# Graph-attention output product moved from fp32 operands to split fp16 high/low operands, with its scaling, semaphores and schedule

A Trainium2 kernel in raw Bass, reviewed for correctness before it was run.

## The reference

~~~python
import numpy as np
import jax
import jax.numpy as jnp
def _softmax(x, axis=-1):
    return jax.nn.softmax(x, axis=axis)
def _gelu(x):
    return jax.nn.gelu(x, approximate=True)
def _silu(x):
    return jax.nn.silu(x)
def _sigmoid(x):
    return jax.nn.sigmoid(x)
def _layernorm(x, axis=-1, eps=1e-05):
    m = jnp.mean(x, axis=axis, keepdims=True)
    v = jnp.var(x, axis=axis, keepdims=True)
    return (x - m) / jnp.sqrt(v + eps)
def _scatter_add(tgt, idx, src, axis=0):
    return tgt.at[idx].add(src)
def _segment_sum(src, seg, n):
    return jax.ops.segment_sum(src, seg, n)
kernel_name = 'mk_adj_resnorm_d4_adj_r2_6814b6'
def setup_inputs(seed: int=0):
    np.random.seed(seed)
    _w = jnp.asarray
    def _rec_inputs():
        import jax
        import jax.numpy as jnp
        _gk = jax.random.key(seed)
        x = -0.0002928 + 1 * jax.random.normal(jax.random.fold_in(_gk, 1), (16, 512, 256), jnp.float32)
        _a = jax.random.bernoulli(jax.random.fold_in(_gk, 2), 0.03125, (512, 512))
        adj = _a.astype(jnp.int32)
        return (x, adj)
    x, adj = _rec_inputs()
    def _L0_gnn_setup():
        import jax, jax.numpy as jnp
        import numpy as np
        D_MODEL = 256
        NUM_HEADS = 8
        D_HEAD = D_MODEL // NUM_HEADS
        B, N = (4, 1024)
        key = jax.random.key(seed)
        ks = jax.random.split(key, 10)
        s = 1.0 / np.sqrt(D_MODEL)
        inp = {'h': jax.random.normal(ks[0], (B, N, D_MODEL), dtype=jnp.float32), 'adj': jax.random.randint(ks[1], (N, N), 0, 2, dtype=jnp.int32), 'Wq': jax.random.uniform(ks[2], (D_MODEL, D_MODEL), jnp.float32, -s, s), 'bq': jax.random.uniform(ks[3], (D_MODEL,), jnp.float32, -s, s), 'Wk': jax.random.uniform(ks[4], (D_MODEL, D_MODEL), jnp.float32, -s, s), 'bk': jax.random.uniform(ks[5], (D_MODEL,), jnp.float32, -s, s), 'Wv': jax.random.uniform(ks[6], (D_MODEL, D_MODEL), jnp.float32, -s, s), 'bv': jax.random.uniform(ks[7], (D_MODEL,), jnp.float32, -s, s), 'Wo': jax.random.uniform(ks[8], (D_MODEL, D_MODEL), jnp.float32, -s, s), 'bo': jax.random.uniform(ks[9], (D_MODEL,), jnp.float32, -s, s)}
        return inp
    _L0_gnn_all = _L0_gnn_setup()
    _L0_gnn_in = {k: v for k, v in _L0_gnn_all.items() if k in ('Wq', 'bq', 'Wk', 'bk', 'Wv', 'bv', 'Wo', 'bo')}
    del _L0_gnn_all
    def _L1_gnn_setup():
        import jax, jax.numpy as jnp
        import numpy as np
        B, K, DIN, DOUT = (32, 64, 256, 256)
        key = jax.random.key(seed)
        k1, k2, k3, k4 = jax.random.split(key, 4)
        x = jax.random.normal(k1, (B, K, DIN), dtype=jnp.float32)
        adj = jax.random.randint(k2, (K, K), 0, 2, dtype=jnp.int32)
        W = jax.random.normal(k3, (DOUT, 2 * DIN), dtype=jnp.float32) * 0.02
        b = jax.random.normal(k4, (DOUT,), dtype=jnp.float32) * 0.02
        return {'x': x, 'adj': adj, 'W': W, 'b': b}
    _L1_gnn_all = _L1_gnn_setup()
    _L1_gnn_in = {k: v for k, v in _L1_gnn_all.items() if k in ('W', 'b')}
    del _L1_gnn_all
    def _L2_gnn_setup():
        import jax, jax.numpy as jnp
        import numpy as np
        B, N, D = (8, 1024, 256)
        NEG_SLOPE = 0.2
        key = jax.random.key(seed)
        k1, k2, k3, k4, k5 = jax.random.split(key, 5)
        x = jax.random.normal(k1, (B, N, D), dtype=jnp.float32)
        adj = jax.random.randint(k2, (N, N), 0, 2, dtype=jnp.int32)
        adj = jnp.maximum(adj, jnp.eye(N, dtype=jnp.int32))
        W = jax.random.normal(k3, (D, D), dtype=jnp.float32) * (1.0 / np.sqrt(D))
        a_src = jax.random.normal(k4, (D,), dtype=jnp.float32) * (1.0 / np.sqrt(D))
        a_dst = jax.random.normal(k5, (D,), dtype=jnp.float32) * (1.0 / np.sqrt(D))
        return {'x': x, 'adj': adj, 'W': W, 'a_src': a_src, 'a_dst': a_dst}
    _L2_gnn_all = _L2_gnn_setup()
    _L2_gnn_in = {k: v for k, v in _L2_gnn_all.items() if k in ('W', 'a_src', 'a_dst')}
    del _L2_gnn_all
    def _L3_gnn_setup():
        import jax, jax.numpy as jnp
        import numpy as np
        B, K, DIN, DOUT = (32, 64, 256, 256)
        key = jax.random.key(seed)
        k1, k2, k3, k4 = jax.random.split(key, 4)
        x = jax.random.normal(k1, (B, K, DIN), dtype=jnp.float32)
        adj = jax.random.randint(k2, (K, K), 0, 2, dtype=jnp.int32)
        W = jax.random.normal(k3, (DOUT, 2 * DIN), dtype=jnp.float32) * 0.02
        b = jax.random.normal(k4, (DOUT,), dtype=jnp.float32) * 0.02
        return {'x': x, 'adj': adj, 'W': W, 'b': b}
    _L3_gnn_all = _L3_gnn_setup()
    _L3_gnn_in = {k: v for k, v in _L3_gnn_all.items() if k in ('W', 'b')}
    del _L3_gnn_all
    return {'x': x, 'adj': adj, 'L0_gnn_Wq': _L0_gnn_in['Wq'], 'L0_gnn_bq': _L0_gnn_in['bq'], 'L0_gnn_Wk': _L0_gnn_in['Wk'], 'L0_gnn_bk': _L0_gnn_in['bk'], 'L0_gnn_Wv': _L0_gnn_in['Wv'], 'L0_gnn_bv': _L0_gnn_in['bv'], 'L0_gnn_Wo': _L0_gnn_in['Wo'], 'L0_gnn_bo': _L0_gnn_in['bo'], 'L1_gnn_W': _L1_gnn_in['W'], 'L1_gnn_b': _L1_gnn_in['b'], 'L2_gnn_W': _L2_gnn_in['W'], 'L2_gnn_a_src': _L2_gnn_in['a_src'], 'L2_gnn_a_dst': _L2_gnn_in['a_dst'], 'L3_gnn_W': _L3_gnn_in['W'], 'L3_gnn_b': _L3_gnn_in['b']}
def reference(x, adj, L0_gnn_Wq, L0_gnn_bq, L0_gnn_Wk, L0_gnn_bk, L0_gnn_Wv, L0_gnn_bv, L0_gnn_Wo, L0_gnn_bo, L1_gnn_W, L1_gnn_b, L2_gnn_W, L2_gnn_a_src, L2_gnn_a_dst, L3_gnn_W, L3_gnn_b):
    import jax
    import jax.numpy as jnp
    def _L0_gnn_ref(h, adj, Wq, bq, Wk, bk, Wv, bv, Wo, bo):
        import jax, jax.numpy as jnp
        import numpy as np
        D_MODEL = 256
        NUM_HEADS = 8
        D_HEAD = D_MODEL // NUM_HEADS
        B, N = (4, 1024)
        b, n, _ = h.shape
        def split_heads(x):
            return x.reshape(b, n, NUM_HEADS, D_HEAD).transpose(0, 2, 1, 3)
        q = split_heads(h @ Wq.T + bq)
        k = split_heads(h @ Wk.T + bk)
        v = split_heads(h @ Wv.T + bv)
        scale = 1.0 / np.sqrt(D_HEAD)
        scores = jnp.einsum('bhqd,bhkd->bhqk', q, k) * scale
        mask = (adj == 0)[None, None, :, :]
        scores = jnp.where(mask, -jnp.inf, scores)
        attn = jax.nn.softmax(scores, axis=-1)
        out = jnp.einsum('bhqk,bhkd->bhqd', attn, v)
        out = out.transpose(0, 2, 1, 3).reshape(b, n, D_MODEL)
        return out @ Wo.T + bo
    def _L1_gnn_ref(x, adj, W, b):
        import jax, jax.numpy as jnp
        import numpy as np
        B, K, DIN, DOUT = (32, 64, 256, 256)
        Din = x.shape[-1]
        Wi, Wj = (W[:, :Din], W[:, Din:])
        mi = jnp.einsum('bkd,od->bko', x, Wi)
        mj = jnp.einsum('bkd,od->bko', x, Wj)
        a = adj.astype(x.dtype)
        deg = a.sum(axis=1)
        out = deg[None, :, None] * (mi + b) + jnp.einsum('ij,bjo->bio', a, mj)
        return out
    def _L2_gnn_ref(x, adj, W, a_src, a_dst):
        import jax, jax.numpy as jnp
        import numpy as np
        B, N, D = (8, 1024, 256)
        NEG_SLOPE = 0.2
        Wh = jnp.einsum('bnd,de->bne', x, W)
        e_src = jnp.einsum('bnd,d->bn', Wh, a_src)
        e_dst = jnp.einsum('bnd,d->bn', Wh, a_dst)
        logits = e_src[:, :, None] + e_dst[:, None, :]
        logits = jnp.where(logits >= 0, logits, NEG_SLOPE * logits)
        mask = (adj == 0)[None, :, :]
        logits = jnp.where(mask, -jnp.inf, logits)
        attn = jax.nn.softmax(logits, axis=-1)
        attn = jnp.nan_to_num(attn, nan=0.0)
        out = jnp.einsum('bnm,bmd->bnd', attn, Wh)
        return out
    def _L3_gnn_ref(x, adj, W, b):
        import jax, jax.numpy as jnp
        import numpy as np
        B, K, DIN, DOUT = (32, 64, 256, 256)
        Din = x.shape[-1]
        Wi, Wj = (W[:, :Din], W[:, Din:])
        mi = jnp.einsum('bkd,od->bko', x, Wi)
        mj = jnp.einsum('bkd,od->bko', x, Wj)
        a = adj.astype(x.dtype)
        deg = a.sum(axis=1)
        out = deg[None, :, None] * (mi + b) + jnp.einsum('ij,bjo->bio', a, mj)
        return out
    x = _layernorm(x + _L0_gnn_ref(x, adj, L0_gnn_Wq, L0_gnn_bq, L0_gnn_Wk, L0_gnn_bk, L0_gnn_Wv, L0_gnn_bv, L0_gnn_Wo, L0_gnn_bo), axis=-1)
    x = _layernorm(x + _L1_gnn_ref(x, adj, L1_gnn_W, L1_gnn_b), axis=-1)
    x = _layernorm(x + _L2_gnn_ref(x, adj, L2_gnn_W, L2_gnn_a_src, L2_gnn_a_dst), axis=-1)
    x = _layernorm(x + _L3_gnn_ref(x, adj, L3_gnn_W, L3_gnn_b), axis=-1)
    return x
_drawn_inputs = setup_inputs
def setup_inputs(seed=0):
    import zlib
    import numpy as np
    out = dict(_drawn_inputs(seed))
    spreads = {}
    factors = {'L0_gnn_bq': 27.168, 'L0_gnn_bk': 64.0}
    for name, (base, spread) in spreads.items():
        noise = np.random.default_rng([zlib.crc32(name.encode()), seed]).standard_normal(out[name].shape)
        drawn = base * np.exp(spread * noise) if base else spread * noise
        out[name] = jnp.asarray(drawn.astype(out[name].dtype))
    for name, factor in factors.items():
        out[name] = (out[name] * factor).astype(out[name].dtype)
    return out
~~~

## The kernel before

This version passed the check below.

Parts that the change does not touch are left out, as marked.

~~~python
from contextlib import ExitStack
import concourse.bass as bass
from concourse import mybir
F32 = mybir.dt.float32
F16 = mybir.dt.float16
BF16 = mybir.dt.bfloat16
I32 = mybir.dt.int32
ALU = mybir.AluOpType
ACT = mybir.ActivationFunctionType
AX = mybir.AxisListType
P = 128
SLOTS = 32
XS = 16.0
WS = 1024.0
AXS = 4.0
EPS = 1e-5
SLOPE = 0.2
FAR = -3.0e38
LAYERS = (0, 1, 2, 3)
UNIT = list(range(32))
WHEN = {
    "sync": {"load_xt": [0], "pack": [24, 25, 31, 31], "load_xr": [44], "store": [123]},
    "gpsimd": {"scale_xt": [17], "split_xt": [18], "split_qk": [22, 23, 24, 30], "shift_xr": [49],
               "split_x1": [79], "add_bias1": [80], "split_x3": [110], "add_bias3": [111],
               "rsqrt": [76, 89, 107, 120]},
    "scalar": {"exp_scores": [33 + u for u in UNIT], "evict_pt": [35 + u for u in UNIT],
               "xt_high": [17], "qk_high": [22, 23, 24, 30], "v_evict": [40, 41], "r_evict": [52, 68],
               "o_high": [55, 71], "x_high1": [79], "ax_high1": [83, 84], "t2_high": [93, 93],
               "exp_gat": [99, 99, 100, 101], "wh_evict": [97, 98], "eT_evict": [101, 102, 103, 104],
               "x_high3": [110], "ax_high3": [114, 115]},
    "vector": {"row_max": [32 + u for u in UNIT], "evict_qk": [22, 23, 24, 30], "sum_inverse": [50, 66],
               "normalise": [54, 70], "o_low": [55, 71], "add_y0": [75, 76], "mean_var0": [76], "apply0": [78],
               "evict_x1T": [81, 82], "ax_low1": [83, 84], "add_mi1": [85, 86], "add_mj1": [87, 88],
               "mean_var1": [89], "apply1": [91], "t2_low": [93, 93], "neighbour_max": [96], "logit_max": [97],
               "logits": [98, 98, 99, 99], "add_yo": [105, 107], "mean_var2": [107], "apply2": [109],
               "evict_x3T": [112, 113], "ax_low3": [114, 115], "add_mi3": [116, 117], "add_mj3": [118, 119],
               "mean_var3": [120], "apply3": [122]},
    "tensor": {"scores": [32 + u for u in UNIT], "transpose_p": [35 + u for u in UNIT],
               "times_v": [44, 45, 52, 53, 60, 61, 68, 69],
               "q": [22, 24], "k": [23, 30], "v": [40, 41], "r": [51, 67], "y0": [74, 75],
               "t1": [81, 82], "ax1": [83, 84], "mi1": [85, 86], "mj1": [87, 88],
               "t2": [93, 93], "db": [95], "s": [96], "wh": [97, 98], "ta": [101, 102, 103, 104], "yo": [104, 106],
               "t3": [112, 113], "ax3": [114, 115], "mi3": [116, 117], "mj3": [118, 119]},
}
SIDE_STAGES = ["q", "k", "v", "r", "y0", "t1", "ax1", "mi1", "mj1", "t2", "db", "s", "wh", "ta", "yo", "t3", "ax3",
               "mi3", "mj3"]
SIDE = [(name, part, slot) for name in SIDE_STAGES for part, slot in enumerate(WHEN["tensor"][name])]
SIDE_BANKS = 3
SIDE_ORDER = sorted(SIDE, key=lambda x: (x[2] % SLOTS, -x[2]))
PLACE = {(n, k): i for i, (n, k, _) in enumerate(SIDE_ORDER)}
SLOT_OF = {(n, k): s for n, k, s in SIDE}
def build(nc, x, xT, adj, adjT, wts, w_gat, a_src, a_dst, b_col_in, b_out, b_layer, out):
    B, N, D = x.shape
    H = 8
    DH = D // H
    NT = N // P
    NC = D // P
    UNITS = H * NT
    GROUP = 8
    LAST = 3
    assert (NT, NC, DH, UNITS) == (4, 2, 32, SLOTS)
    SCORE = 1.0 / DH ** 0.5 / (XS * XS)
    HALF = N // 2
    RING = 4
    assert UNITS % RING == 0
    with ExitStack() as ctx:
        def sb(name, shape, dt):
            return ctx.enter_context(nc.sbuf_tensor(name, shape, dt))
        def sem(name):
            return ctx.enter_context(nc.semaphore(name))
        NW = len(wts)
# ... lines 72 to 74 left out
        WH = {n: w_hi[:, i] for i, n in enumerate(names)}
        WL = {n: w_lo[:, i] for i, n in enumerate(names)}
# ... lines 77 to 108 left out
        o16 = sb("o16", [P, N], F32)
        o_h = sb("o_h", [P, NC, N], F16)
        o_l = sb("o_l", [P, NC, N], F16)
        res = {L: sb(f"res{L}", [P, NT, D], F32) for L in (1, 2, 3)}
        stats = sb("stats", [P, 4, NT, 6], F32)
        mv = sb("mv", [P, 4, NT, 2], F32)
        ve = sb("ve", [P, 4, NT], F32)
        rstd = sb("rstd", [P, 4, NT], F32)
        h_ = {L: sb(f"x{L}_h", [P, NT, D], F16) for L in (1, 3)}
        l_ = {L: sb(f"x{L}_l", [P, NT, D], F16) for L in (1, 3)}
        t_ = {L: sb(f"x{L}T", [P, 2, NC, N], F16) for L in (1, 2, 3)}
        ax = {L: sb(f"ax{L}", [P, 2, NC, N], F16) for L in (1, 3)}
        wh = sb("wh", [P, NT, D], F32)
        zm = sb("zm", [P, NT, N], F32)
        zs = sb("zs", [P, 2, N], F32)
        dmax = sb("dmax", [P, NT], F32)
        scol = sb("scol", [P, NT], F32)
        mcol = sb("mcol", [P, 2, NT], F32)
        nm2 = sb("nm2", [P, NT], F32)
        e = sb("e", [P, 2, N], F32)
        esum = sb("esum", [P, NT], F32)
        esum2 = sb("esum2", [P, NT], F32)
        einv = sb("einv", [P, NT], F32)
        eT = sb("eT", [P, NT, N], F32)
        b_row = p[:, 0, :].rearrange("p (l d) -> p l d", l=2)
        wab = p[:, 1, :].rearrange("p (a c q) -> p a c q", a=2, c=NC)
        ab = v[:, 0:2, :]
        wg = v[:, 2:4, :]
        stage_w = pT[:].rearrange("p a g k q -> p (a g k q)")[:, 0:NW * NC * D].rearrange(
            "p (w c d) -> p w c d", w=NW, c=NC)
        stage_adj = zm[:].bitcast(I32)
        stage_adjT = eT[:].bitcast(I32)
        edge = z[:]
        s_ps = [ctx.enter_context(nc.psum_tensor(f"s_ps{i}", [P, N], F32)) for i in range(2)]
        pt_ps = [ctx.enter_context(nc.psum_tensor(f"pt_ps{i}", [P, N], F32)) for i in range(2)]
        o_ps = ctx.enter_context(nc.psum_tensor("o_ps", [P, N], F32))
        side_ps = [ctx.enter_context(nc.psum_tensor(f"side_ps{i}", [P, N], F32)) for i in range(SIDE_BANKS)]
        setup_pool = sem("setup_pool")
        setup_act = sem("setup_act")
        setup_dve = sem("setup_dve")
        wab_ready, w_ready, b_ready = sem("wab_ready"), sem("w_ready"), sem("b_ready")
        qk_w_loaded, w_loaded, adj_loaded, row_loaded, b_qkv_loaded = (
            sem("qk_w_loaded"), sem("w_loaded"), sem("adj_loaded"), sem("row_loaded"), sem("b_qkv_loaded"))
        empty_step, power0_ready = sem("empty_step"), sem("power0_ready")
# ... lines 153 to 165 left out
        y0_done, y0_ready = sem("y0_done"), sem("y0_ready")
        st_ready = [sem(f"st_ready{L}") for L in LAYERS]
        mv_ready = [sem(f"mv_ready{L}") for L in LAYERS]
        ve_ready = [sem(f"ve_ready{L}") for L in LAYERS]
        rstd_ready = [sem(f"rstd_ready{L}") for L in LAYERS]
        ln_ready = [sem(f"ln_ready{L}") for L in LAYERS]
        two = lambda name: {L: sem(f"{name}{L}") for L in (1, 3)}
        bias_added = two("bias_added")
        x_hi, x_lo, xT_done, xT_ready = two("x_hi"), two("x_lo"), two("xT_done"), two("xT_ready")
        ax_done, ax_hi, ax_lo = two("ax_done"), two("ax_hi"), two("ax_lo")
        mi_done, mi_ready, mj_done, mj_ready = two("mi_done"), two("mi_ready"), two("mj_done"), two("mj_ready")
        t2_done, t2_hi, t2_lo = sem("t2_done"), sem("t2_hi"), sem("t2_lo")
        db_done, zm_ready, s_col_done, scol_ready, wh_done, wh_ready = (
            sem("db_done"), sem("zm_ready"), sem("s_col_done"), sem("scol_ready"), sem("wh_done"), sem("wh_ready"))
        m_step, nm2_ready, zs_ready, lz_ready, e_ready, einv_step, einv_ready = (
            sem("m_step"), sem("nm2_ready"), sem("zs_ready"), sem("lz_ready"), sem("e_ready"), sem("einv_step"),
            sem("einv_ready"))
        ta_done, eT_ready, yo_done, y2_ready = sem("ta_done"), sem("eT_ready"), sem("yo_done"), sem("y2_ready")
        def count(per, b, k=0):
            value = per * b + k
            return max(0, value) if isinstance(value, int) else value
        def early(eng, value):
            if not isinstance(value, int):
                eng.compute_val(value)
            return value
        bank_read = {
            "q": (qk_ready, 4, lambda k: 2 * k + 1), "k": (qk_ready, 4, lambda k: 2 * k + 2),
            "v": (v_ready, 2, lambda k: k + 1), "r": (r_ready, 2, lambda k: k + 1),
            "y0": (y0_ready, 2, lambda k: k + 1),
            "t2": (t2_lo, 2, lambda k: k + 1), "db": (zm_ready, NT, lambda k: NT), "s": (scol_ready, 1, lambda k: 1),
            "wh": (wh_ready, 2, lambda k: k + 1), "ta": (eT_ready, NT, lambda k: k + 1),
            "yo": (y2_ready, NT, lambda k: 2 * k + 2),
        }
        for L in (1, 3):
            bank_read[f"t{L}"] = (xT_ready[L], 2, lambda k: k + 1)
            bank_read[f"ax{L}"] = (ax_lo[L], 2, lambda k: k + 1)
            bank_read[f"mi{L}"] = (mi_ready[L], NT, lambda k: 2 * k + 2)
            bank_read[f"mj{L}"] = (mj_ready[L], 2, lambda k: k + 1)
        def side_bank(name, part):
            return side_ps[PLACE[name, part] % SIDE_BANKS]
        def bank_free(name, part, b):
            me = PLACE[name, part]
            step, place = b + SLOT_OF[name, part] // SLOTS, me
# ... lines 209 to 238 left out
        def _(sp):
# ... lines 240 to 246 left out
            sp.dma_start(stage_adj, adj.rearrange("(t p) j -> p t j", p=P)).then_inc(adj_loaded, 16)
            sp.dma_start(stage_adjT, adjT.rearrange("(t p) j -> p t j", p=P)).then_inc(adj_loaded, 16)
            sp.dma_start(wg, w_gat.rearrange("(c p) o -> p c o", p=P)).then_inc(row_loaded, 16)
            for to, row in ((ab[:, 0, :], a_src), (ab[:, 1, :], a_dst), (bo_row[:], b_out),
# ... lines 251 to 362 left out
        def _(act):
            act.wait_ge(qk_w_loaded, 32)
            act.activation(w_hi[:, 0:2], stage_w[:, 0:2], ACT.Copy, scale=WS).then_inc(setup_act, 1)
            act.wait_ge(w_loaded, 16 * (NW - 2))
            act.activation(w_hi[:, 2:NW], stage_w[:, 2:NW], ACT.Copy, scale=WS).then_inc(setup_act, 1)
            def exp_scores(b, u):
                act.wait_ge(z_ready, count(UNITS, b, u + 1))
# ... lines 370 to 373 left out
            def evict_pt(b, u):
# ... lines 375 to 378 left out
                act.activation(pT[:, grp % 2, g, :, P * (t % 2):P * (t % 2) + P],
                               pt_ps[u % 2][:].rearrange("p (k q) -> p k q", k=NT), ACT.Copy).then_inc(pt_ready, 1)
            def xt_high(b):
                act.wait_ge(xt_scaled, count(1, b + 1))
                act.wait_ge(v_done, count(2, b))
                act.activation(xt_h[:], xt[:], ACT.Copy).then_inc(xt_hi, 1)
            def qk_high(b, n):
                act.wait_ge(qk_ready, count(4, b, n + 1))
                act.wait_ge(packed[n], count(192, b))
                act.activation(qk_h[:, n, :], qk[:, n % 2, :], ACT.Copy).then_inc(qk_hi, 1)
            def v_evict(b, i):
                act.wait_ge(v_done, count(2, b, i + 1))
                act.wait_ge(pv_done, count(4, b))
                act.activation(v[:, 2 * i:2 * i + 2, :].rearrange("p t d -> p (t d)"), side_bank("v", i)[:],
                               ACT.Copy, scale=1.0 / (XS * WS)).then_inc(v_ready, 1)
            def r_evict(b, c):
                act.wait_ge(r_done, count(NC, b, c + 1))
                act.wait_ge(o_lo, count(NC, b, c))
                act.activation(o16[:], side_bank("r", c)[:], ACT.Copy, scale=XS).then_inc(r_ready, 1)
            def o_high(b, c):
                act.wait_ge(o_ready, count(NC, b, c + 1))
                act.wait_ge(y0_done, count(2, b))
                act.wait_ge(b_ready, 1)
                act.activation(o_h[:, c, :], o16[:], ACT.Identity, bias=b_col[:, 2, c:c + 1],
                               scale=1.0).then_inc(o_hi, 1)
            def x_high(b, L):
                act.wait_ge(ln_ready[L - 1], count(NT, b + 1))
                act.wait_ge(ax_done[L], count(NC, b))
                act.activation(h_[L][:], res[L][:], ACT.Copy).then_inc(x_hi[L], 1)
            def ax_high(b, L, c):
                act.wait_ge(ax_done[L], count(NC, b, c + 1))
                act.wait_ge(mj_done[L], count(2, b))
                act.activation(ax[L][:, 0, c, :], side_bank(f"ax{L}", c)[:], ACT.Copy,
                               scale=AXS / XS).then_inc(ax_hi[L], 1)
            def t2_high(b, c):
                act.wait_ge(t2_done, count(NC, b, c + 1))
                act.wait_ge(wh_done, count(2, b))
                act.activation(t_[2][:, 0, c, :], side_bank("t2", c)[:], ACT.Copy).then_inc(t2_hi, 1)
            def wh_evict(b, i):
                act.wait_ge(wh_done, count(2, b, i + 1))
                act.wait_ge(yo_done, count(2, b))
                act.activation(wh[:, 2 * i:2 * i + 2, :].rearrange("p t d -> p (t d)"), side_bank("wh", i)[:],
                               ACT.Copy, scale=1.0 / (XS * WS)).then_inc(wh_ready, 1)
            def exp_gat(b, t):
                act.wait_ge(lz_ready, count(NT, b, t + 1))
                act.wait_ge(nm2_ready, count(1, b + 1))
                act.wait_ge(ta_done, count(NT, b, t - 1))
                act.wait_ge(einv_ready, count(1, b))
                act.activation(e[:, t % 2, :], zm[:, t, :], ACT.Exp, bias=nm2[:, t:t + 1], scale=1.0,
                               accum_out=esum[:, t:t + 1]).then_inc(e_ready, 1)
            def eT_evict(b, t):
                act.wait_ge(ta_done, count(NT, b, t + 1))
                act.wait_ge(yo_done, count(2, b))
                act.activation(eT[:, :, P * t:P * t + P],
                               side_bank("ta", t)[:].rearrange("p (k q) -> p k q", k=NT),
                               ACT.Copy).then_inc(eT_ready, 1)
            def step(j):
                at = WHEN["scalar"]
                for slot in range(SLOTS):
                    for u, b in due(j, slot, at["exp_scores"]):
                        exp_scores(b, u)
                    for u, b in due(j, slot, at["evict_pt"]):
                        evict_pt(b, u)
                    for _, b in due(j, slot, at["x_high3"]):
                        x_high(b, 3)
                    for c, b in due(j, slot, at["ax_high3"]):
                        ax_high(b, 3, c)
                    for t, b in due(j, slot, at["eT_evict"]):
                        eT_evict(b, t)
                    for t, b in due(j, slot, at["exp_gat"]):
                        exp_gat(b, t)
                    for i, b in due(j, slot, at["wh_evict"]):
                        wh_evict(b, i)
                    for c, b in due(j, slot, at["t2_high"]):
                        t2_high(b, c)
                    for c, b in due(j, slot, at["ax_high1"]):
                        ax_high(b, 1, c)
                    for _, b in due(j, slot, at["x_high1"]):
                        x_high(b, 1)
                    for c, b in due(j, slot, at["r_evict"]):
                        r_evict(b, c)
                    for c, b in due(j, slot, at["o_high"]):
                        o_high(b, c)
                    for i, b in due(j, slot, at["v_evict"]):
                        v_evict(b, i)
# ... lines 464 to 467 left out
                if isinstance(j, int) and j == 0:
                    act.wait_ge(wab_ready, 1)
                    act.activation(wab_h[:], wab, ACT.Copy, scale=WS).then_inc(setup_act, 1)
            run_steps(act, step)
        @block.vector
        def _(dve):
            dve.wait_ge(b_qkv_loaded, 16)
            dve.tensor_scalar(b_col[:], b_col[:], XS, None, ALU.mult).then_inc(b_col_ready, 1)
            dve.wait_ge(setup_act, 1)
            dve.scalar_tensor_tensor(w_lo[:, 0:2].rearrange("p w c d -> p (w c d)"),
                                     stage_w[:, 0:2].rearrange("p w c d -> p (w c d)"), WS,
                                     w_hi[:, 0:2].rearrange("p w c d -> p (w c d)"),
                                     ALU.mult, ALU.subtract).then_inc(w_ready, 1)
            dve.wait_ge(setup_act, 2)
            dve.scalar_tensor_tensor(w_lo[:, 2:NW].rearrange("p w c d -> p (w c d)"),
                                     stage_w[:, 2:NW].rearrange("p w c d -> p (w c d)"), WS,
                                     w_hi[:, 2:NW].rearrange("p w c d -> p (w c d)"),
                                     ALU.mult, ALU.subtract).then_inc(w_ready, 1)
            dve.wait_ge(adj_loaded, 32)
            dve.tensor_scalar(mask[:], stage_adj, 0.0, FAR, ALU.is_equal, ALU.mult).then_inc(mask_ready, 1)
            def setup_rest():
                dve.tensor_scalar(edge, stage_adj, 0.0, None, ALU.not_equal).then_inc(setup_dve, 1)
                dve.tensor_reduce(deg[:], stage_adj, AX.X, ALU.add).then_inc(setup_dve, 1)
                dve.tensor_copy(aT[:], stage_adjT).then_inc(setup_dve, 1)
                dve.wait_ge(setup_dve, 3)
                dve.tensor_scalar(deg_s[:], deg[:], 1.0 / WS, None, ALU.mult).then_inc(setup_dve, 1)
                dve.tensor_reduce(edges[:, 0, :], edge, AX.X, ALU.add).then_inc(empty_step, 1)
                dve.wait_ge(empty_step, 1)
                dve.reciprocal(edges[:, 1, :], edges[:, 0, :]).then_inc(empty_step, 1)
                dve.wait_ge(empty_step, 2)
                dve.tensor_scalar(power0[:], edges[:, 1, :], 0.0, -0.5, ALU.mult, ALU.add).then_inc(power0_ready, 1)
                dve.wait_ge(row_loaded, 16 * 6)
                for i in range(2):
                    for c in range(NC):
                        dve.tensor_tensor_reduce(zs[:, 0, 0:D], wg[:, c, :], ab[:, i, :], 1.0, 0.0,
                                                 ALU.mult, ALU.add, wa[:, i, c:c + 1]).then_inc(setup_dve, 1)
                        dve.wait_ge(setup_dve, 5 + 2 * i + c)
                dve.wait_ge(setup_pool, 5)
# ... lines 506 to 509 left out
                for i, L in enumerate((1, 3)):
                    for t in range(NT):
                        dve.tensor_scalar(deg_b[L][:, t, :], b_row[:, i, :], deg[:, t:t + 1], XS, ALU.mult, ALU.mult)
                dve.tensor_scalar(bo_row[:], bo_row[:], XS, None, ALU.mult).then_inc(b_ready, 1)
                dve.wait_ge(setup_act, 3)
                dve.scalar_tensor_tensor(wab_l[:].rearrange("p a c q -> p (a c q)"), p[:, 1, :], WS,
                                         wab_h[:].rearrange("p a c q -> p (a c q)"),
                                         ALU.mult, ALU.subtract).then_inc(setup_dve, 1)
            def row_max(b, u):
                t = unit(u)[0]
# ... lines 520 to 525 left out
            def evict_qk(b, n):
# ... lines 527 to 529 left out
                dve.tensor_scalar(qk[:, n % 2, :], side_bank("qk"[n % 2], n // 2)[:], 1.0 / WS,
                                  b_col[:, n % 2, n // 2:n // 2 + 1], ALU.mult, ALU.add).then_inc(qk_ready, 1)
            def sum_inverse(b, c):
                dve.wait_ge(p_ready, count(UNITS, b, UNITS // 2 * (c + 1)))
# ... lines 534 to 547 left out
            def add_y0(b, i):
# ... lines 549 to 553 left out
                dve.scalar_tensor_tensor(
                    res[1][:, 2 * i:2 * i + 2, :].rearrange("p t d -> p (t d)"), side_bank("y0", i)[:], 1.0 / WS,
                    xr[:, 2 * i:2 * i + 2, :].rearrange("p t d -> p (t d)"),
                    ALU.mult, ALU.add).then_inc(y0_ready, 1)
            def ln_stats(b, L, t, src):
                dve.bn_stats(stats[:, L, t, :], src[:, t, :]).then_inc(st_ready[L], 1)
# ... lines 560 to 565 left out
            def ln_apply(b, L, src, dst):
                dve.wait_ge(rstd_ready[L], count(1, b + 1))
                for t in range(NT):
                    dve.tensor_scalar(dst[:, t, :], src[:, t, :], mv[:, L, t, 0:1], rstd[:, L, t:t + 1],
                                      ALU.subtract, ALU.mult).then_inc(ln_ready[L], 1)
            def xT_evict(b, L, w):
                dve.wait_ge(xT_done[L], count(2, b, w + 1))
                dve.wait_ge(mi_done[L], count(2, b))
                dve.tensor_copy(t_[L][:, w].rearrange("p c n -> p (c n)"),
                                side_bank(f"t{L}", w)[:].bitcast(F16)).then_inc(xT_ready[L], 1)
            def ax_low(b, L, c):
                dve.wait_ge(ax_hi[L], count(NC, b, c + 1))
                dve.scalar_tensor_tensor(ax[L][:, 1, c, :], side_bank(f"ax{L}", c)[:], AXS / XS, ax[L][:, 0, c, :],
                                         ALU.mult, ALU.subtract).then_inc(ax_lo[L], 1)
            def add_mi(b, L, i):
                dve.wait_ge(mi_done[L], count(2, b, i + 1))
                dve.wait_ge(bias_added[L], count(1, b + 1))
                for t in (2 * i, 2 * i + 1):
                    dve.scalar_tensor_tensor(res[L][:, t, :], side_bank(f"mi{L}", i)[:, D * (t % 2):D * (t % 2) + D],
                                             deg_s[:, t:t + 1], res[L][:, t, :],
                                             ALU.mult, ALU.add).then_inc(mi_ready[L], 1)
            def add_mj(b, L, i):
                dve.wait_ge(mj_done[L], count(2, b, i + 1))
                dve.wait_ge(mi_ready[L], count(NT, b, 2 * i + 2))
                pair = res[L][:, 2 * i:2 * i + 2, :].rearrange("p t d -> p (t d)")
                dve.scalar_tensor_tensor(pair, side_bank(f"mj{L}", i)[:], XS / (AXS * WS), pair,
                                         ALU.mult, ALU.add).then_inc(mj_ready[L], 1)
            def stats_mj(b, L, i):
                dve.wait_ge(mj_ready[L], count(2, b, i + 1))
                for t in (2 * i, 2 * i + 1):
                    ln_stats(b, L, t, res[L])
            def t2_low(b, c):
                dve.wait_ge(t2_hi, count(NC, b, c + 1))
                dve.tensor_tensor(t_[2][:, 1, c, :], side_bank("t2", c)[:], t_[2][:, 0, c, :],
                                  ALU.subtract).then_inc(t2_lo, 1)
            def neighbour_max(b):
                done, freed = early(dve, count(1, b + 1)), early(dve, count(NT, b))
                dve.wait_ge(setup_pool, 1)
                dve.wait_ge(db_done, done)
                dve.wait_ge(e_ready, freed)
                for t in range(NT):
                    dve.tensor_tensor_reduce(zm[:, t, :], side_bank("db", 0)[:], mask[:, t, :], 1.0 / (XS * WS),
                                             FAR, ALU.add, ALU.max, dmax[:, t:t + 1]).then_inc(zm_ready, 1)
            def logit_max(b):
                dve.wait_ge(s_col_done, count(1, b + 1))
                dve.tensor_scalar(scol[:], side_bank("s", 0)[:, 0:NT], 1.0 / (XS * WS), None,
                                  ALU.mult).then_inc(scol_ready, 1)
                dve.wait_ge(scol_ready, count(1, b + 1))
                dve.wait_ge(zm_ready, count(NT, b + 1))
                dve.tensor_tensor(mcol[:, 0, :], dmax[:], scol[:], ALU.add).then_inc(m_step, 1)
                dve.wait_ge(m_step, count(2, b, 1))
                dve.scalar_tensor_tensor(mcol[:, 1, :], mcol[:, 0, :], SLOPE, mcol[:, 0, :],
                                         ALU.mult, ALU.max).then_inc(m_step, 1)
                dve.wait_ge(m_step, count(2, b, 2))
                dve.tensor_scalar(nm2[:], mcol[:, 1, :], -1.0e30, -1.0, ALU.max, ALU.mult).then_inc(nm2_ready, 1)
            def logits(b, t):
                dve.wait_ge(lz_ready, count(NT, b, t - 1))
                dve.tensor_scalar(zs[:, t % 2, :], zm[:, t, :], scol[:, t:t + 1], SLOPE,
                                  ALU.add, ALU.mult).then_inc(zs_ready, 1)
                dve.wait_ge(zs_ready, count(NT, b, t + 1))
                dve.scalar_tensor_tensor(zm[:, t, :], zm[:, t, :], scol[:, t:t + 1], zs[:, t % 2, :],
                                         ALU.add, ALU.max).then_inc(lz_ready, 1)
            def gat_inverse(b):
                dve.wait_ge(e_ready, count(NT, b + 1))
                dve.tensor_scalar(esum2[:], esum[:], 1.0e-30, 1.0 / XS, ALU.max, ALU.mult).then_inc(einv_step, 1)
                dve.wait_ge(einv_step, count(1, b + 1))
                dve.reciprocal(einv[:], esum2[:]).then_inc(einv_ready, 1)
            def add_yo(b, i):
                dve.wait_ge(yo_done, count(2, b, i + 1))
                dve.wait_ge(einv_ready, count(1, b + 1))
                for t in (2 * i, 2 * i + 1):
                    dve.scalar_tensor_tensor(res[2][:, t, :], side_bank("yo", i)[:, D * (t % 2):D * (t % 2) + D],
                                             einv[:, t:t + 1], res[2][:, t, :],
                                             ALU.mult, ALU.add).then_inc(y2_ready, 1)
            def stats_y0(b, i):
                dve.wait_ge(y0_ready, count(2, b, i + 1))
                for t in (2 * i, 2 * i + 1):
                    ln_stats(b, 0, t, res[1])
            def stats_yo(b, i):
                dve.wait_ge(y2_ready, count(NT, b, 2 * i + 2))
                for t in (2 * i, 2 * i + 1):
                    ln_stats(b, 2, t, res[2])
            def step(j):
                at = WHEN["vector"]
                for slot in range(SLOTS):
# ... lines 651 to 658 left out
                    for i, b in due(j, slot, at["add_mj3"]):
                        add_mj(b, 3, i)
                        stats_mj(b, 3, i)
                    for _, b in due(j, slot, at["mean_var3"]):
                        ln_mean_var(b, 3)
                    for _, b in due(j, slot, at["apply3"]):
                        ln_apply(b, 3, res[3], res[3])
                    for i, b in due(j, slot, at["add_yo"]):
                        if i == 0:
                            gat_inverse(b)
                        add_yo(b, i)
                        stats_yo(b, i)
                    for _, b in due(j, slot, at["mean_var2"]):
                        ln_mean_var(b, 2)
                    for _, b in due(j, slot, at["apply2"]):
                        dve.wait_ge(stored, count(16, b))
                        ln_apply(b, 2, res[2], res[3])
                    for c, b in due(j, slot, at["t2_low"]):
                        t2_low(b, c)
                    for _, b in due(j, slot, at["neighbour_max"]):
                        neighbour_max(b)
                    for _, b in due(j, slot, at["logit_max"]):
                        logit_max(b)
                    for t, b in due(j, slot, at["logits"]):
                        logits(b, t)
# ... lines 684 to 715 left out
        def _(pe):
# ... lines 717 to 726 left out
            def transpose_p(b, u):
                pe.wait_ge(p_ready, count(UNITS, b, u + 1))
                pe.wait_ge(pt_ready, count(UNITS, b, u - 1))
                for k in range(NT):
                    mm = pe.transpose(pt_ps[u % 2][:, P * k:P * k + P], p[:, u % RING, P * k:P * k + P], ident[:])
                mm.then_inc(pt_done, 1)
            def times_v(b, grp, part):
                c, th = divmod(grp, 2)
# ... lines 735 to 745 left out
                if part == 1:
                    mm.then_inc(pv_done, 1)
            def product(dst, pairs):
                for n, (lhs, rhs) in enumerate(pairs):
                    mm = pe.matmul(dst, lhs, rhs, start=(n == 0), stop=(n == len(pairs) - 1))
# ... lines 751 to 765 left out
            def project_qk(b, n):
# ... lines 767 to 770 left out
                bank = side_bank(w, n // 2)
                project_T(bank, w, n // 2, xt_h, xt_l).then_inc(qk_done, 1)
            def values(b, i):
                pe.wait_ge(*bank_free("v", i, b))
                bank = side_bank("v", i)
                project(bank, "v", i, xt_h, xt_l).then_inc(v_done, 1)
            def spread_inverse(b, c):
                pe.wait_ge(rinv_ready, count(NC, b, c + 1))
                pe.wait_ge(*bank_free("r", c, b))
                bank = side_bank("r", c)
                for t in range(NT):
                    mm = pe.transpose(bank[:, P * t:P * t + P], rinv[:, t].rearrange("p g d -> p (g d)"), ident[:])
                mm.then_inc(r_done, 1)
            def output(b, i):
                pe.wait_ge(o_hi, count(NC, b + 1))
                pe.wait_ge(o_lo, count(NC, b + 1))
                pe.wait_ge(*bank_free("y0", i, b))
                bank = side_bank("y0", i)
                project(bank, "o", i, o_h, o_l).then_inc(y0_done, 1)
            def transpose_x(b, L, w):
                pe.wait_ge((x_hi, x_lo)[w][L], count(1, b + 1))
# ... lines 792 to 794 left out
                for c in range(NC):
                    for t in range(NT):
                        mm = pe.transpose(bank[:, N * c + P * t:N * c + P * t + P], src[:, t, P * c:P * c + P],
                                          ident16[:])
                mm.then_inc(xT_done[L], 1)
            def aggregate(b, L, c):
                pe.wait_ge(*bank_free(f"ax{L}", c, b))
                bank = side_bank(f"ax{L}", c)
                pairs = [(s[L][:, t, P * c:P * c + P], aT[:, t, :]) for s in (h_, l_) for t in range(NT)]
                product(bank[:], pairs).then_inc(ax_done[L], 1)
            def own_term(b, L, i):
                pe.wait_ge(xT_ready[L], count(2, b + 1))
                pe.wait_ge(*bank_free(f"mi{L}", i, b))
                bank = side_bank(f"mi{L}", i)
                project(bank, f"{L}i", i, t_[L][:, 0], t_[L][:, 1]).then_inc(mi_done[L], 1)
            def neighbour_term(b, L, i):
                pe.wait_ge(ax_lo[L], count(NC, b + 1))
                pe.wait_ge(*bank_free(f"mj{L}", i, b))
                bank = side_bank(f"mj{L}", i)
                project(bank, f"{L}j", i, ax[L][:, 0], ax[L][:, 1]).then_inc(mj_done[L], 1)
            def transpose_x2(b, c):
                pe.wait_ge(ln_ready[1], count(NT, b + 1))
                pe.wait_ge(*bank_free("t2", c, b))
                bank = side_bank("t2", c)
                for t in range(NT):
                    mm = pe.transpose(bank[:, P * t:P * t + P], res[2][:, t, P * c:P * c + P], ident[:])
                mm.then_inc(t2_done, 1)
            def gat_dst(b):
                pe.wait_ge(t2_lo, count(NC, b + 1))
                pe.wait_ge(*bank_free("db", 0, b))
                bank = side_bank("db", 0)
                pairs = [q for k in range(NC) for q in split_pairs(wab_h[:, 1, k, :], wab_l[:, 1, k, :],
                                                                   t_[2][:, 0, k, :], t_[2][:, 1, k, :])]
                product(bank[:], pairs).then_inc(db_done, 1)
            def gat_src(b):
                pe.wait_ge(*bank_free("s", 0, b))
                bank = side_bank("s", 0)
                for t in range(NT):
# ... lines 833 to 835 left out
                    mm = product(bank[:, t:t + 1], pairs)
                mm.then_inc(s_col_done, 1)
            def gat_wh(b, i):
                pe.wait_ge(*bank_free("wh", i, b))
                bank = side_bank("wh", i)
                project(bank, "2", i, t_[2][:, 0], t_[2][:, 1]).then_inc(wh_done, 1)
            def transpose_e(b, t):
                pe.wait_ge(e_ready, count(NT, b, t + 1))
                pe.wait_ge(*bank_free("ta", t, b))
                bank = side_bank("ta", t)
                for k in range(NT):
                    mm = pe.transpose(bank[:, P * k:P * k + P], e[:, t % 2, P * k:P * k + P], ident[:])
                mm.then_inc(ta_done, 1)
            def gat_out(b, i, t):
                pe.wait_ge(eT_ready, count(NT, b, t + 1))
                if t % 2 == 0:
                    pe.wait_ge(wh_ready, count(2, b + 1))
                    pe.wait_ge(*bank_free("yo", i, b))
                bank = side_bank("yo", i)
                mm = product(bank[:, D * (t % 2):D * (t % 2) + D],
                             [(eT[:, k, P * t:P * t + P], wh[:, k, :]) for k in range(NT)])
                if t % 2 == 1:
                    mm.then_inc(yo_done, 1)
            def step(j):
                at = WHEN["tensor"]
                if isinstance(j, int) and j == 1:
                    pe.wait_ge(w_ready, 2)
                    pe.wait_ge(setup_dve, 9)
                for slot in range(SLOTS):
                    for u, b in due(j, slot, at["scores"]):
                        scores(b, u)
                    for u, b in due(j, slot, at["transpose_p"]):
                        transpose_p(b, u)
# ... lines 869 to 904 left out
def kernel(x, adj, L0_gnn_Wq, L0_gnn_bq, L0_gnn_Wk, L0_gnn_bk, L0_gnn_Wv, L0_gnn_bv, L0_gnn_Wo, L0_gnn_bo,
# ... lines 906 to 911 left out
    def given(name, a):
        a = np.ascontiguousarray(a)
        arrays[name] = a
        return nc.dram_tensor(name, a.shape, mybir.dt.from_np(a.dtype), kind="ExternalInput").ap()
    D = x.shape[2]
# ... lines 917 to 924 left out
    out = nc.dram_tensor("out", x.shape, F32, kind="ExternalOutput").ap()
# ... lines 926 to 931 left out
~~~

## The change

The third layer's product of attention weights and projected features used fp32 operands. The change stores both operands as a pair of fp16 tensors, a rounded high part written by ScalarE and a remainder written by VectorE, and multiplies them through `split_pairs` as the other projections already do. The weights are scaled by `ES` and the features keep their `XS` factor, and `gat_inverse` now folds `ES` out again. The single "ready" semaphores become hi/lo pairs, and the PSUM banks are released on the lo step.

~~~diff
--- before.py
+++ after.py
@@ -11,8 +11,9 @@
 P = 128
 SLOTS = 32
 XS = 16.0
 WS = 1024.0
+ES = 1024.0
 AXS = 4.0
 EPS = 1e-5
 SLOPE = 0.2
 FAR = -3.0e38
@@ -25,15 +26,15 @@
                "rsqrt": [76, 89, 107, 120]},
     "scalar": {"exp_scores": [33 + u for u in UNIT], "evict_pt": [35 + u for u in UNIT],
                "xt_high": [17], "qk_high": [22, 23, 24, 30], "v_evict": [40, 41], "r_evict": [52, 68],
                "o_high": [55, 71], "x_high1": [79], "ax_high1": [83, 84], "t2_high": [93, 93],
-               "exp_gat": [99, 99, 100, 101], "wh_evict": [97, 98], "eT_evict": [101, 102, 103, 104],
+               "exp_gat": [99, 99, 100, 101], "wh_high": [97, 98], "eT_high": [101, 102, 103, 104],
                "x_high3": [110], "ax_high3": [114, 115]},
     "vector": {"row_max": [32 + u for u in UNIT], "evict_qk": [22, 23, 24, 30], "sum_inverse": [50, 66],
                "normalise": [54, 70], "o_low": [55, 71], "add_y0": [75, 76], "mean_var0": [76], "apply0": [78],
                "evict_x1T": [81, 82], "ax_low1": [83, 84], "add_mi1": [85, 86], "add_mj1": [87, 88],
                "mean_var1": [89], "apply1": [91], "t2_low": [93, 93], "neighbour_max": [96], "logit_max": [97],
-               "logits": [98, 98, 99, 99], "add_yo": [105, 107], "mean_var2": [107], "apply2": [109],
+               "logits": [98, 98, 99, 99], "wh_low": [97, 98], "eT_low": [101, 102, 103, 104], "add_yo": [105, 107], "mean_var2": [107], "apply2": [109],
                "evict_x3T": [112, 113], "ax_low3": [114, 115], "add_mi3": [116, 117], "add_mj3": [118, 119],
                "mean_var3": [120], "apply3": [122]},
     "tensor": {"scores": [32 + u for u in UNIT], "transpose_p": [35 + u for u in UNIT],
                "times_v": [44, 45, 52, 53, 60, 61, 68, 69],
@@ -117,9 +118,9 @@
         h_ = {L: sb(f"x{L}_h", [P, NT, D], F16) for L in (1, 3)}
         l_ = {L: sb(f"x{L}_l", [P, NT, D], F16) for L in (1, 3)}
         t_ = {L: sb(f"x{L}T", [P, 2, NC, N], F16) for L in (1, 2, 3)}
         ax = {L: sb(f"ax{L}", [P, 2, NC, N], F16) for L in (1, 3)}
-        wh = sb("wh", [P, NT, D], F32)
+        wh = sb("wh", [P, 2, NT, D], F16)
         zm = sb("zm", [P, NT, N], F32)
         zs = sb("zs", [P, 2, N], F32)
         dmax = sb("dmax", [P, NT], F32)
         scol = sb("scol", [P, NT], F32)
@@ -128,17 +129,17 @@
         e = sb("e", [P, 2, N], F32)
         esum = sb("esum", [P, NT], F32)
         esum2 = sb("esum2", [P, NT], F32)
         einv = sb("einv", [P, NT], F32)
-        eT = sb("eT", [P, NT, N], F32)
+        eT = sb("eT", [P, 2, NT, N], F16)
         b_row = p[:, 0, :].rearrange("p (l d) -> p l d", l=2)
         wab = p[:, 1, :].rearrange("p (a c q) -> p a c q", a=2, c=NC)
         ab = v[:, 0:2, :]
         wg = v[:, 2:4, :]
         stage_w = pT[:].rearrange("p a g k q -> p (a g k q)")[:, 0:NW * NC * D].rearrange(
             "p (w c d) -> p w c d", w=NW, c=NC)
         stage_adj = zm[:].bitcast(I32)
-        stage_adjT = eT[:].bitcast(I32)
+        stage_adjT = eT[:].rearrange("p w t n -> p (w t n)").bitcast(I32).rearrange("p (t n) -> p t n", t=NT)
         edge = z[:]
         s_ps = [ctx.enter_context(nc.psum_tensor(f"s_ps{i}", [P, N], F32)) for i in range(2)]
         pt_ps = [ctx.enter_context(nc.psum_tensor(f"pt_ps{i}", [P, N], F32)) for i in range(2)]
         o_ps = ctx.enter_context(nc.psum_tensor("o_ps", [P, N], F32))
@@ -174,14 +175,16 @@
         x_hi, x_lo, xT_done, xT_ready = two("x_hi"), two("x_lo"), two("xT_done"), two("xT_ready")
         ax_done, ax_hi, ax_lo = two("ax_done"), two("ax_hi"), two("ax_lo")
         mi_done, mi_ready, mj_done, mj_ready = two("mi_done"), two("mi_ready"), two("mj_done"), two("mj_ready")
         t2_done, t2_hi, t2_lo = sem("t2_done"), sem("t2_hi"), sem("t2_lo")
-        db_done, zm_ready, s_col_done, scol_ready, wh_done, wh_ready = (
-            sem("db_done"), sem("zm_ready"), sem("s_col_done"), sem("scol_ready"), sem("wh_done"), sem("wh_ready"))
+        db_done, zm_ready, s_col_done, scol_ready, wh_done, wh_hi, wh_lo = (
+            sem("db_done"), sem("zm_ready"), sem("s_col_done"), sem("scol_ready"), sem("wh_done"), sem("wh_hi"),
+            sem("wh_lo"))
         m_step, nm2_ready, zs_ready, lz_ready, e_ready, einv_step, einv_ready = (
             sem("m_step"), sem("nm2_ready"), sem("zs_ready"), sem("lz_ready"), sem("e_ready"), sem("einv_step"),
             sem("einv_ready"))
-        ta_done, eT_ready, yo_done, y2_ready = sem("ta_done"), sem("eT_ready"), sem("yo_done"), sem("y2_ready")
+        ta_done, eT_hi, eT_lo, yo_done, y2_ready = (
+            sem("ta_done"), sem("eT_hi"), sem("eT_lo"), sem("yo_done"), sem("y2_ready"))
         def count(per, b, k=0):
             value = per * b + k
             return max(0, value) if isinstance(value, int) else value
         def early(eng, value):
@@ -192,9 +195,9 @@
             "q": (qk_ready, 4, lambda k: 2 * k + 1), "k": (qk_ready, 4, lambda k: 2 * k + 2),
             "v": (v_ready, 2, lambda k: k + 1), "r": (r_ready, 2, lambda k: k + 1),
             "y0": (y0_ready, 2, lambda k: k + 1),
             "t2": (t2_lo, 2, lambda k: k + 1), "db": (zm_ready, NT, lambda k: NT), "s": (scol_ready, 1, lambda k: 1),
-            "wh": (wh_ready, 2, lambda k: k + 1), "ta": (eT_ready, NT, lambda k: k + 1),
+            "wh": (wh_lo, 2, lambda k: k + 1), "ta": (eT_lo, NT, lambda k: k + 1),
             "yo": (y2_ready, NT, lambda k: 2 * k + 2),
         }
         for L in (1, 3):
             bank_read[f"t{L}"] = (xT_ready[L], 2, lambda k: k + 1)
@@ -413,26 +416,26 @@
             def t2_high(b, c):
                 act.wait_ge(t2_done, count(NC, b, c + 1))
                 act.wait_ge(wh_done, count(2, b))
                 act.activation(t_[2][:, 0, c, :], side_bank("t2", c)[:], ACT.Copy).then_inc(t2_hi, 1)
-            def wh_evict(b, i):
+            def wh_high(b, i):
                 act.wait_ge(wh_done, count(2, b, i + 1))
                 act.wait_ge(yo_done, count(2, b))
-                act.activation(wh[:, 2 * i:2 * i + 2, :].rearrange("p t d -> p (t d)"), side_bank("wh", i)[:],
-                               ACT.Copy, scale=1.0 / (XS * WS)).then_inc(wh_ready, 1)
+                act.activation(wh[:, 0, 2 * i:2 * i + 2, :].rearrange("p t d -> p (t d)"), side_bank("wh", i)[:],
+                               ACT.Copy, scale=1.0 / WS).then_inc(wh_hi, 1)
             def exp_gat(b, t):
                 act.wait_ge(lz_ready, count(NT, b, t + 1))
                 act.wait_ge(nm2_ready, count(1, b + 1))
                 act.wait_ge(ta_done, count(NT, b, t - 1))
                 act.wait_ge(einv_ready, count(1, b))
                 act.activation(e[:, t % 2, :], zm[:, t, :], ACT.Exp, bias=nm2[:, t:t + 1], scale=1.0,
                                accum_out=esum[:, t:t + 1]).then_inc(e_ready, 1)
-            def eT_evict(b, t):
+            def eT_high(b, t):
                 act.wait_ge(ta_done, count(NT, b, t + 1))
                 act.wait_ge(yo_done, count(2, b))
-                act.activation(eT[:, :, P * t:P * t + P],
+                act.activation(eT[:, 0, :, P * t:P * t + P],
                                side_bank("ta", t)[:].rearrange("p (k q) -> p k q", k=NT),
-                               ACT.Copy).then_inc(eT_ready, 1)
+                               ACT.Copy, scale=ES).then_inc(eT_hi, 1)
             def step(j):
                 at = WHEN["scalar"]
                 for slot in range(SLOTS):
                     for u, b in due(j, slot, at["exp_scores"]):
@@ -442,14 +445,14 @@
                     for _, b in due(j, slot, at["x_high3"]):
                         x_high(b, 3)
                     for c, b in due(j, slot, at["ax_high3"]):
                         ax_high(b, 3, c)
-                    for t, b in due(j, slot, at["eT_evict"]):
-                        eT_evict(b, t)
+                    for t, b in due(j, slot, at["eT_high"]):
+                        eT_high(b, t)
                     for t, b in due(j, slot, at["exp_gat"]):
                         exp_gat(b, t)
-                    for i, b in due(j, slot, at["wh_evict"]):
-                        wh_evict(b, i)
+                    for i, b in due(j, slot, at["wh_high"]):
+                        wh_high(b, i)
                     for c, b in due(j, slot, at["t2_high"]):
                         t2_high(b, c)
                     for c, b in due(j, slot, at["ax_high1"]):
                         ax_high(b, 1, c)
@@ -624,11 +627,22 @@
                                   ALU.add, ALU.mult).then_inc(zs_ready, 1)
                 dve.wait_ge(zs_ready, count(NT, b, t + 1))
                 dve.scalar_tensor_tensor(zm[:, t, :], zm[:, t, :], scol[:, t:t + 1], zs[:, t % 2, :],
                                          ALU.add, ALU.max).then_inc(lz_ready, 1)
+            def wh_low(b, i):
+                dve.wait_ge(wh_hi, count(2, b, i + 1))
+                dve.scalar_tensor_tensor(wh[:, 1, 2 * i:2 * i + 2, :].rearrange("p t d -> p (t d)"),
+                                         side_bank("wh", i)[:], 1.0 / WS,
+                                         wh[:, 0, 2 * i:2 * i + 2, :].rearrange("p t d -> p (t d)"),
+                                         ALU.mult, ALU.subtract).then_inc(wh_lo, 1)
+            def eT_low(b, t):
+                dve.wait_ge(eT_hi, count(NT, b, t + 1))
+                dve.scalar_tensor_tensor(eT[:, 1, :, P * t:P * t + P],
+                                         side_bank("ta", t)[:].rearrange("p (k q) -> p k q", k=NT), ES,
+                                         eT[:, 0, :, P * t:P * t + P], ALU.mult, ALU.subtract).then_inc(eT_lo, 1)
             def gat_inverse(b):
                 dve.wait_ge(e_ready, count(NT, b + 1))
-                dve.tensor_scalar(esum2[:], esum[:], 1.0e-30, 1.0 / XS, ALU.max, ALU.mult).then_inc(einv_step, 1)
+                dve.tensor_scalar(esum2[:], esum[:], 1.0e-30, ES, ALU.max, ALU.mult).then_inc(einv_step, 1)
                 dve.wait_ge(einv_step, count(1, b + 1))
                 dve.reciprocal(einv[:], esum2[:]).then_inc(einv_ready, 1)
             def add_yo(b, i):
                 dve.wait_ge(yo_done, count(2, b, i + 1))
@@ -667,8 +681,12 @@
                         if i == 0:
                             gat_inverse(b)
                         add_yo(b, i)
                         stats_yo(b, i)
+                    for t, b in due(j, slot, at["eT_low"]):
+                        eT_low(b, t)
+                    for i, b in due(j, slot, at["wh_low"]):
+                        wh_low(b, i)
                     for _, b in due(j, slot, at["mean_var2"]):
                         ln_mean_var(b, 2)
                     for _, b in due(j, slot, at["apply2"]):
                         dve.wait_ge(stored, count(16, b))
@@ -846,15 +864,17 @@
                 for k in range(NT):
                     mm = pe.transpose(bank[:, P * k:P * k + P], e[:, t % 2, P * k:P * k + P], ident[:])
                 mm.then_inc(ta_done, 1)
             def gat_out(b, i, t):
-                pe.wait_ge(eT_ready, count(NT, b, t + 1))
+                pe.wait_ge(eT_lo, count(NT, b, t + 1))
                 if t % 2 == 0:
-                    pe.wait_ge(wh_ready, count(2, b + 1))
+                    pe.wait_ge(wh_lo, count(2, b + 1))
                     pe.wait_ge(*bank_free("yo", i, b))
                 bank = side_bank("yo", i)
-                mm = product(bank[:, D * (t % 2):D * (t % 2) + D],
-                             [(eT[:, k, P * t:P * t + P], wh[:, k, :]) for k in range(NT)])
+                o = slice(P * t, P * t + P)
+                pairs = [q for k in range(NT) for q in split_pairs(eT[:, 0, k, o], eT[:, 1, k, o],
+                                                                   wh[:, 0, k, :], wh[:, 1, k, :])]
+                mm = product(bank[:, D * (t % 2):D * (t % 2) + D], pairs)
                 if t % 2 == 1:
                     mm.then_inc(yo_done, 1)
             def step(j):
                 at = WHEN["tensor"]
~~~

## The check

The check is the build for the chip, then a run in the instruction-level simulator with its race detector on. The run must end, and the outputs must be finite and agree with the reference within bounds. The ways it can end:

A. it passes
B. a data race: two accesses to the same memory (SBUF, PSUM or DRAM) that nothing orders, a PSUM bank conflict among them
C. a semaphore race: a wait that different increments can meet, or an increment or clear that is not ordered with a wait and can change what the wait sees
D. deadlock or hang: instructions wait on each other for ever, whether the build finds the cycle, the simulator stops, or the run times out
E. NaN or inf turns up in an output or on the way
F. wrong values: finite, but they differ from the reference by more than the check allows
G. a read of memory that was never written or still holds another tile's data, or an access out of bounds
H. the build refuses the kernel: no space, an operand or instruction that the hardware rules do not allow, or a check of the builder such as low-precision accumulation
I. the chip stops the program with an error

## The review, before the run

**Scaling.** The `wh` bank holds XS·WS·Wh, so `scale=1.0 / WS` leaves XS·Wh. `eT` holds ES·e, and `einv` is now 1/(ES·esum). `yo * einv` is therefore XS·attn·Wh, the same quantity as before, when `einv` was XS/esum and `wh` was unscaled. WS and ES are powers of two, so the DVE remainder uses exactly the value that ACT rounded.

**Range.** e ≤ 1 gives at most 1024. XS·Wh is around 16, far below the fp16 limit. Lo parts that fall subnormal cost about 1e-7 of full scale. For an empty row esum2 is about 1e-27, its inverse about 1e27, and zero times that is zero.

**`wh` buffer.** ACT writes hi after `wh_done` and `act.wait_ge(yo_done, count(2, b))`. DVE writes lo after `wh_hi` ≥ 2b+i+1, which carries the `yo_done` wait with it. PE reads after `wh_lo` ≥ 2(b+1). The next sample's hi write is ordered after DVE's read of hi through `wh_lo` → `yo_done`.

**`eT` buffer.** The same chain holds with four increments per sample: `eT_hi`, then `eT_lo`, then `pe.wait_ge(eT_lo, count(NT, b, t + 1))`. Query tile t needs only transposed tile t. Each new semaphore has one incrementing engine, so no wait can be met by a foreign increment.

**PSUM.** ACT and DVE now both read the `wh` and `ta` banks. The PSUM page says even two reads of one bank by different engines collide. Here `eT_low` waits on `eT_hi` for the same t, and `wh_low` on `wh_hi` for the same i. `bank_read` names `wh_lo` and `eT_lo`, so the next tenant waits for the last reader. Sorting the 38 side entries over three banks gives ta0 after wh0, ta1 after wh1, ta2 after r1, ta3 after ta0, yo0 after ta1, v0 after ta2 and v1 after ta3. Each waits for a DVE event in an earlier slot.

**Deadlock.** This is where DVE gains waits.
- Slot 97: `wh_low(0)` waits for ACT at 97, then PE at 97, then `zm_ready` from DVE at 96. `logit_max` sits behind it, but its `scol_ready` is first needed by r1 at PE slot 3 of the step.
- Slot 98: `wh_low(1)` reaches back to `t2_lo` at 93.
- Slots 101 to 104: `eT_low(t)` waits for ACT and PE in the same slot. ACT's `exp_gat(3)` at 101 waits for ta1 at PE 102. That needs `wh_lo(1)` from DVE 98 and attention units whose `row_max` ran by DVE slot 4 of the step. None leads to a later DVE entry.
- `add_yo(0)` at 105 needs `eT_lo` ≥ 2 and `add_yo(1)` needs 4; all are issued by 104.

**Setup alias.** `eT` is 2·4·512·2 = 8192 bytes per partition, and `stage_adjT` is 4·512·4 = 8192. The flatten, bitcast and regroup give [P, 4, 512]. `wh` stays at 4096 bytes. The first `eT_high` comes steps after `aT` was copied out, as before.

**Operands.** `eT_low` uses one PSUM input, one SBUF input and an immediate, which respects the one-PSUM-input rule. Its two free dims [4, 128] are the least trusted place. Every other visible `scalar_tensor_tensor` has a single free dim, several of them flattened explicitly. The DVE operand page says the three-3-D-pattern layout has no immediates, but two free dims need less, so a refusal looks unlikely. The fp16-to-I32 bitcast is the second such place.

**Matmul.** The arguments follow `gat_dst`'s order (lhs hi, lhs lo, rhs hi, rhs lo). Each half-bank group is finished before the next `start`, so cleared accumulate bits do no harm. Two extra semaphores should fit.

**Disjoint strided accesses.** ACT's `eT_high(t+1)` and DVE's read of tile t interleave in address but share no byte. The earlier version already had PE reads inside that strided write span.

Chances: A 89%, B 2%, C 1%, D 2%, E 0.5%, F 1.5%, G 0.5%, H 3%, I 0.5%.

Forecast: A

## The result

The version passed the check.

## Why

The run ended and the output was finite and within bounds. The reasons below are read from the code.

**Scale bookkeeping.** The `wh` bank holds XS·WS·Wh. `scale=1.0 / WS` leaves XS·Wh in `wh`, and `scale=ES` puts ES·e in `eT`, so the product is ES·XS·Σ e·Wh. `esum2` is now ES·max(esum, 1e-30), and `einv` is its reciprocal. `add_yo` therefore adds XS·Σ attn·Wh, which is what the earlier version added with XS/esum and an unscaled `wh`. Keeping `1.0 / (XS * WS)` in both `wh_high` and `wh_low` would have made the term 16 times too small: finite and wrong.

**Remainders.** DVE forms bank·ES − hi with the constant ACT used to form hi, and both constants are powers of two. The remainder therefore starts from the value ACT rounded. Two different constants would have left a large value in the low part, whose own fp16 rounding would then lose the precision the split is for.

**Reuse of `wh` and `eT`.** ACT writes the high part after `act.wait_ge(yo_done, count(2, b))`. DVE writes the low part after `dve.wait_ge(eT_hi, count(NT, b, t + 1))`, which inherits that wait. PE reads after `pe.wait_ge(eT_lo, count(NT, b, t + 1))`. The next high write follows `yo_done`, hence `eT_lo`, hence DVE's read of the old high part. Had `gat_out` waited on `eT_hi`, the order of the low part's write before PE's read would have rested on the `yo` bank's releases rather than on this wait.

**PSUM banks with two readers.** The Trainium skill, in "PSUM — Partial Sum Buffer", says two engines reading one bank and quadrant at once collide. `eT_low` waits for the `eT_hi` of its own tile, so DVE's read follows ACT's. `bank_read` names `wh_lo` and `eT_lo`, the last reader. Leaving the high semaphore there could have let a later tenant write while DVE still read: in bank 2, `yo` 0 follows `ta` 1, and its first product's own wait on `eT_lo` covers only tile 0.

**Waits added to DVE.**
- At slot 97 `wh_low(0)` needs ACT 97 and PE 97, and PE needs `zm_ready` from DVE 96.
- At 98 `wh_low(1)` reaches back to `t2_lo` from 93.
- At 102 `eT_low(1)` needs ACT 102. ACT reaches that after `exp_gat(3)` at 101, which needs `ta` 1 from PE 102. PE needs `wh_lo` for part 1, from DVE 98.

Every chain ends at an earlier DVE entry. A low step listed ahead of the DVE entry that its own chain needs would have closed a cycle.

**Setup alias.** The split `eT` is 2·4·512·2 = 8192 bytes per partition, equal to the int32 staging of 4·512·4. The flatten, bitcast and regroup restore [P, 4, 512].

**What the evidence does not settle.** It is one pass, with no variant run. That each named slip fails as described is not run. `split_pairs`, `due` and most of `bank_free` are among the lines left out, so whether the low·low product is included cannot be told. The margin to the error bound and any change in speed are not shown.

## On a chip

A chip run is not run. The semaphores order ACT's and DVE's reads of the `wh` and `ta` banks, so the collision the PSUM page describes should not arise there; that rests on the code. Nothing shown says how the chip's engines treat the subnormal fp16 values that small remainders become.

## The review in hindsight

The forecast was right. The deciding step was to trace each of DVE's new waits back through ACT and PE to an earlier DVE entry, and to check that `bank_read` names the last reader of each bank. The scale algebra closed the wrong-value case.

Two statements are loose, and neither changes the outcome. "Each waits for a DVE event in an earlier slot" is false for `ta` 2. Its predecessor in bank 0 is `r` 1, and `r_ready` is incremented by ACT in `r_evict`, listed at 68. That is slot 4 of the step, before `ta` 2 at slot 7, so the conclusion stands.

"Lo parts that fall subnormal cost about 1e-7 of full scale" depends on how subnormals are treated. If they are kept, the fp16 subnormal spacing is 2^-24, about 6e-8 in absolute terms, which is about 6e-11 of the 1024 scale and 4e-9 of 16. If they were flushed to zero, the loss would be up to 2^-14, about 6e-8 of 1024 and 4e-6 of 16.

The doubt over the two free dims of `eT_low` was reasonable to raise. The build accepted that operand, and the fp16-to-int32 view of `eT` with it.

## What to carry to other kernels

When one eviction becomes two on different engines, check three things: the second reader waits for the first, the bank's release names the last reader, and the consumer waits for the last writer. The Trainium skill, in "PSUM — Partial Sum Buffer", makes the first a matter of correctness even for two reads. When operands gain scale factors, multiply them all the way to the place where they are divided out. When an in-order engine gains waits, follow each one back until it reaches an earlier entry of that same engine.
